# A change to a kernel

A Trainium2 kernel in raw Bass. Each change is traced through the code before it is run; then its result is given, and at the end why.

## The inputs

From the reference program:

~~~python
kernel_name = 'mk_decoder_preln_d1_seqx_r8_1812f3'
~~~

The reference program's inputs, by name, type and shape:

~~~text
x: float32 [8, 128, 512]
ctx_4096: float32 [8, 128, 512]
pos_BxS2: int32 [8, 128]
mask_BxSxS2_ik0: int32 [8, 128, 128]
L0_attn_Wq: float32 [512, 512]
L0_attn_Wk: float32 [512, 128]
L0_attn_Wv: float32 [512, 128]
L0_attn_Wo: float32 [512, 512]
L0_xattn_Wq: float32 [512, 4096]
L0_xattn_Wk: float32 [512, 1024]
L0_xattn_Wv: float32 [512, 1024]
L0_xattn_Wo: float32 [4096, 512]
L0_ffn_router_weight: float32 [64, 512]
L0_ffn_router_bias: float32 [64]
L0_ffn_expert_bias: float32 [64, 512]
~~~

## The kernel

This version passes the check below. Parts that the changes do not touch are left out, as marked.

~~~python
from contextlib import ExitStack
import math
import concourse.bass as bass
from concourse import mybir
F32 = mybir.dt.float32
F32R = mybir.dt.float32r
I32 = mybir.dt.int32
U32 = mybir.dt.uint32
ALU = mybir.AluOpType
ACT = mybir.ActivationFunctionType
AX = mybir.AxisListType
P = 128
NB = 8
E = 512
EC = E // P
NU = 8
UH = 4
NG = 8
GH = 4
SD = 16
XD = 128
MAXPOS = 512
SELF_SCALE = 1.0 / math.sqrt(SD)
CROSS_SCALE = 1.0 / math.sqrt(XD)
NEG = -float(2 ** 100)
BIG = 3.0e38
EPS = 1e-5
NE = 64
TOP = 8
RING = 4
VZ = 9 * SD
HALF_TOK = 4 * P
def decoder(nc, x, ctx, pos, mask, wq_s, wk_s, wv_s, wo_s, wq_x, wk_x, wv_x, wo_x,
            router_w, router_b, expert_b, c_ident, c_causal, c_rope_self, c_rope_cross, c_rows, out):
    k_dram = nc.dram_tensor("k_cross", (NG, XD, NB * P), F32, kind="Internal").ap()
    v_dram = nc.dram_tensor("v_cross", (NB, P, NG * XD), F32, kind="Internal").ap()
    with ExitStack() as whole:
        def sem(name):
            return whole.enter_context(nc.semaphore(name))
        def keep(name, shape, dt=F32):
            return whole.enter_context(nc.sbuf_tensor(name, shape, dt))
        bank = [whole.enter_context(nc.psum_tensor(f"bank{i}", [P, 512], F32)) for i in range(8)]
        ident = keep("ident", [P, P])
        X = keep("X", [P, NB, E])
# ... lines 45 to 61 left out
        def one(name, shape, dt=F32):
            return first.enter_context(nc.sbuf_tensor(name, shape, dt))
# ... lines 64 to 98 left out
        def two(name, shape, dt=F32):
            return second.enter_context(nc.sbuf_tensor(name, shape, dt))
# ... lines 101 to 110 left out
        Q = two("Q", [P, GH, NB * P])
# ... lines 112 to 118 left out
        def three(name, shape, dt=F32):
            return third.enter_context(nc.sbuf_tensor(name, shape, dt))
# ... lines 121 to 169 left out
        xn3_ready, xn3T_ps, xn3T_ready = sem("xn3_ready"), sem("xn3T_ps"), sem("xn3T_ready")
        rwT_ps, rwT_ready, lg_ps, ffn_step = sem("rwT_ps"), sem("rwT_ready"), sem("lg_ps"), sem("ffn_step")
        lsh_ready, wd_ready = sem("lsh_ready"), sem("wd_ready")
        lex_done, wdT_ps, wdT_ready = sem("lex_done"), sem("wdT_ps"), sem("wdT_ready")
        mix_ps, fin_ready = sem("mix_ps"), sem("fin_ready")
        ONE, STORE_ONE = 1, 16
        sp_passed, dve_passed = sem("sp_passed"), sem("dve_passed")
        HALVES = [(half, slice(half * UH // 2, (half + 1) * UH // 2)) for half in range(2)]
        CROSS0 = NB * NU
        PIECES = [(half, head) for half in range(2) for head in range(GH)]
        LEAD = 7
        TURN_ROW = {2: 0, 3: 1, 4: 2, 5: 3, 6: 4, 7: 5}
        TURN_BANK = [7, 7, 7, 7, 7, 6, 5, 6]
        TABLE_ROWS = {2: (0, 2), 3: (2, 4), 4: (4, 6), 6: (6, 8)}
        BATCHES = [(0, 3), (3, 6), (6, 8)]
        MIX_BANK = [2, 3, 6, 2, 3, 6, 7, 0]
        def piece_at(slot):
            n = slot + LEAD
            return (0, n) if n < 8 else (1, n - 8)
        def row(t, b):
            return t[:, bass.ds(b, 1), :].rearrange("p o n -> p (o n)")
        def as_read(t):
            return t.bitcast(F32)
# ... lines 193 to 198 left out
        SELF_W, KEY_W, VALUE_W = 3, 7, 11
        POOL_W = (3, 5, 7)
        places = [ring[:, 0:2, :], ring[:, 2:4, :], vx[:].rearrange("p (i n) -> p i n", i=2), kxT[:], kxr[:],
                  wo1[:, 0:2, :], wo1[:, 2:4, :]]
        def wait_for_split(engine, n):
            by_pool = len([k for k in POOL_W if k < n])
            engine.wait_ge(weight_l, n - by_pool)
            if by_pool:
                engine.wait_ge(pool_weight_l, by_pool)
        def loaded(k):
            return places[k % len(places)].rearrange("p i n -> p (i n)").rearrange("p (c n) -> p c n",
                                                                                   c=weights1[k][3])
# ... lines 211 to 232 left out
            def cross_weights(g, u):
                if u < GH:
                    source = wq_x[:, bass.ds(g * (GH * XD) + u * XD, XD)].rearrange("(c p) n -> p c n", p=P)
                    to = ring[:, u % RING, :].rearrange("p (c n) -> p c n", c=EC)
                else:
                    source = wo_x[bass.ds(g * (GH * XD) + (u - GH) * XD, XD), :]
                    to = ring[:, u % RING, :]
                sp.dma_start(to, source).then_inc(ring_in[u % RING], 16)
# ... lines 241 to 293 left out
        def _(pool):
# ... lines 295 to 306 left out
            def normalise(i, n, read):
                pool.wait_ge(pT_ps, ONE + read)
                for half, h in HALVES:
                    pool.wait_ge(rsum_ready, ONE + 2 * n + half + 1)
                    nc.gpsimd.tensor_tensor(probs[:, i, h], exps[:, i, h],
                                            rsums[:, i, h].unsqueeze(2).to_broadcast([P, UH // 2, P]), ALU.mult)\
                        .then_inc(prob_ready, 1)
            def query_sum(r):
                pool.wait_ge(qab_done, ONE + r + 1)
                pool.wait_ge(qT_ps, ONE + r)
                by_group = "p (g j d) -> p g j d"
                nc.gpsimd.tensor_tensor(qr[:].rearrange("p (j g d) -> p g j d", j=GH, g=NG),
                                        qa[:].rearrange(by_group, g=NG, j=GH), qb[:].rearrange(by_group, g=NG, j=GH),
                                        ALU.add).then_inc(qr_ready, 1)
            def spread_keys_high(r):
                pool.wait_ge(kT_hs, ONE + r + 1)
                pool.wait_ge(s_ready, ONE + r * NU)
                nc.gpsimd.tensor_tensor(kTz_h[:], as_read(kT_h[:]).unsqueeze(1).to_broadcast([P, NG, P]),
                                        rows[:].unsqueeze(2).to_broadcast([P, NG, P]), ALU.mult).then_inc(kTz_hs, 1)
            def cross_key_sum(r, i):
                pool.wait_ge(kxab_done, ONE + 2 * r + i + 1)
                pool.wait_ge(kxT_ps, ONE + 2 * r)
                nc.gpsimd.tensor_tensor(kxr[:, i], kxa[:], kxb[:], ALU.add).then_inc(kxr_ready, 1)
            def self_slot(r, u, last):
                n = r * NU + u
                if u == 6 and not last:
                    spread_keys_high(r + 1)
                if not last or u + 1 < NU:
                    normalise((u + 1) % 2, n + 1, n)
                if u < 2:
                    cross_key_sum(r, u)
                if u == 2 and not last:
                    query_sum(r + 1)
            def split_pool(ks):
                for k in ks:
                    pool.wait_ge(weight_h, k + 1)
                    high, part = weights1[k][0:2]
                    nc.gpsimd.tensor_tensor(part, loaded(k), as_read(high), ALU.subtract).then_inc(pool_weight_l, 1)
# ... lines 345 to 368 left out
            def rotary_sum(m, half, head, i):
                pool.wait_ge(rope_ab, ONE + m + 1)
                nc.gpsimd.tensor_tensor(Q[:, head, half * HALF_TOK:(half + 1) * HALF_TOK], ra[:, i], rb[:, i],
                                        ALU.add).then_inc(q_ready, 1)
# ... lines 373 to 378 left out
            def group(g, i, last):
                for b in range(NB):
                    n = CROSS0 + g * NU + b
                    if not last:
                        split_low(g + 1, 1 - i, b)
                    if b + 2 < NB or not last:
                        normalise(b % 2, n + 2, n + 1)
                    ahead, k = piece_at(b)
                    if not (ahead and last):
                        half, head = PIECES[k]
                        pool.wait_ge(s_ready, ONE + CROSS0 + (g + ahead - 1) * NU + half * 4 + 4)
                        rotary_sum(g * 8 + LEAD + b, half, head, (LEAD + b) % 2)
                    if last and b == 2:
                        pool.wait_ge(qp_done, ONE + NG * 8)
                        pool.wait_ge(rope_ab, ONE + NG * 8)
                        pool.wait_ge(prob_ready, ONE + 2 * (n + 3))
                        nc.gpsimd.memset(wdT[NE:P, :], 0.0).then_inc(rest_zero, 1)
                        pool.wait_ge(rest_zero, 1)
                        nc.gpsimd.memset(eb[NE:P, :], 0.0).then_inc(rest_zero, 1)
                        pool.wait_ge(rest_zero, 2)
# ... lines 399 to 404 left out
        def _(act):
            for started in (v_hs, xnT_hs, cxT_hs, v_taken, v_ready, vx_ready, qT_hs, kT_hs, kxT_ready, exp_done, pT_ready,
                            at_ready, oT_hs, ring_h):
                act.sem_inc(started, ONE)
            def spread_of(first_row, end_row, measured):
                act.wait_ge(mv_done, measured)
                nc.scalar.activation(spread[:, first_row:end_row], mean_var[:, first_row:end_row, 1], ACT.Sqrt,
                                     bias=eps[:, 0:1]).then_inc(spread_done, 1)
            loads = [0]
            def load_table(function):
                n = loads[0]
                loads[0] += 1
                nc.scalar.activation(unused[:, n:n + 1], eps[:], function)
            def exponentials(i, n, used):
                act.wait_ge(prob_ready, ONE + 2 * used)
                for half, heads in HALVES:
                    act.wait_ge(masked, ONE + 2 * n + half + 1)
                    for h in range(heads.start, heads.stop):
                        last = nc.scalar.activation(exps[:, i, h, :], neg_scores[:, i, h, :], ACT.Exp,
                                                    bias=neg_max[:, i, h:h + 1], scale=-1.0,
                                                    accum_out=sums[:, i, h:h + 1])
                    last.then_inc(exp_done, 1)
            def take_probsT(i, n, used, ps):
                act.wait_ge(pT_ps, ONE + n + 1)
                act.wait_ge(av_done, ONE + used)
                nc.scalar.copy(probsT[:, i], ps[:].rearrange("p (h q) -> p h q", h=UH)).then_inc(pT_ready, 1)
            def split_high1(ks):
                for k in ks:
                    act.wait_ge(weight_in[k], 16 * len(weights1[k][2]))
                    nc.scalar.copy(weights1[k][0], loaded(k)).then_inc(weight_h, 1)
            def take_xnT(r):
                act.wait_ge(xnT_ps, ONE + r + 1)
                act.wait_ge(kv_ps, ONE + r)
                nc.scalar.copy(xnT_h[:], bank[7][:].rearrange("p (c t) -> p c t", c=EC)).then_inc(xnT_hs, 1)
            def take_v(r):
                act.wait_ge(kv_ps, ONE + r + 1)
                act.wait_ge(kab_done, ONE + r + 1)
                act.wait_ge(v_ready, ONE + r)
                nc.scalar.copy(vs[:], bank[6][:, P:2 * P]).then_inc(v_taken, 1)
            def place_v(r):
                act.wait_ge(v_taken, ONE + r + 1)
                act.wait_ge(av_done, ONE + r * NU)
                nc.scalar.copy(vz[:].rearrange("p (g c) -> p g c", c=VZ)[:, :, 0:SD],
                               vs[:].rearrange("p (g d) -> p g d", d=SD)).then_inc(v_ready, 1)
            def take_kT(r):
                act.wait_ge(kT_ps, ONE + r + 1)
                act.wait_ge(kTz_hs, ONE + r)
                nc.scalar.copy(kT_h[:], bank[6][:, 0:P]).then_inc(kT_hs, 1)
            def take_qT(r):
                act.wait_ge(qT_ps, ONE + r + 1)
                act.wait_ge(s_ready, ONE + r * NU)
                nc.scalar.copy(qT_h[:], bank[7][:].rearrange("p (j t) -> p j t", j=GH)).then_inc(qT_hs, 1)
            def take_cxT(r):
                act.wait_ge(cxT_ps, ONE + r + 1)
                act.wait_ge(vx_ps, ONE + 2 * r)
                nc.scalar.copy(cxT_h[:], bank[5][:].rearrange("p (c t) -> p c t", c=EC)).then_inc(cxT_hs, 1)
            def take_kxT(r, i):
                act.wait_ge(kxT_ps, ONE + 2 * r + i + 1)
                wait_for_split(act, VALUE_W)
                act.wait_ge(kv_stored, STORE_ONE + 32 * r)
                nc.scalar.copy(kxT[:, 4 * i:4 * i + 4, :], bank[5 + i][:].rearrange("p (g t) -> p g t", g=4))\
                    .then_inc(kxT_ready, 1)
            def take_vx(r, i):
                act.wait_ge(vx_ps, ONE + 2 * r + i + 1)
                nc.scalar.copy(vx[:, i * 512:(i + 1) * 512], bank[5][:]).then_inc(vx_ready, 1)
            def take_attention(r):
                act.wait_ge(av_done, ONE + r * NU + NU)
                act.wait_ge(o_ps, ONE + r)
                nc.scalar.copy(atT[:], bank[4][:].rearrange("p (j t) -> p j t", j=GH)).then_inc(at_ready, 1)
            def self_slot(r, u, last):
                n = r * NU + u
                take_probsT(u % 2, n, r * NU + max(u - 1, 0), bank[2 + u % 2])
                if u == 6 and not last:
                    take_qT(r + 1)
                if u == 7:
                    take_attention(r)
                if not last or u + 1 < NU:
                    exponentials((u + 1) % 2, n + 1, n)
                if u == 1 and not last:
                    take_xnT(r + 1)
                if u == 3:
# ... lines 486 to 494 left out
                if u == 6:
                    take_vx(r, 1)
                if u == 7 and not last:
                    place_v(r + 1)
                    take_cxT(r + 1)
            act.wait_ge(eps_set, 1)
            load_table(ACT.Sqrt)
            spread_of(0, 1, 1)
            take_cxT(0)
            split_high1(range(0, 2))
# ... lines 505 to 507 left out
            take_kT(0)
            spread_of(1, NB, NB)
            load_table(ACT.Exp)
            take_qT(0)
            act.wait_ge(vz_zero, 1)
# ... lines 513 to 526 left out
                    to = wq_h[:, u].rearrange("p c n -> p (c n)")
                    if not first_group:
                        act.wait_ge(qp_done, ONE + g * 8 - 8 + 5 + u)
                else:
                    to = wo_h[:, i, u - GH, :]
                    if not first_group:
                        act.wait_ge(y_done, ONE + g * NU - NU)
                nc.scalar.copy(to, piece).then_inc(ring_h, 1)
            def values_high(g, i):
                act.wait_ge(kv_in, 32 * (g + 1))
                nc.scalar.copy(v_h[:, i], v_in[:]).then_inc(v_hs, 1)
            def take_xn2T(b):
                act.wait_ge(xn2T_ps, b + 1)
                nc.scalar.copy(xn2T_h[:, :, b * P:(b + 1) * P],
                               bank[TURN_BANK[b]][:].rearrange("p (c t) -> p c t", c=EC)).then_inc(xn2T_hs, 1)
            for u in range(1, NU):
                self_slot(NB - 1, u, True)
                if u == 1:
                    load_table(ACT.Sqrt)
                    spread_of(0, NB - 1, 2 * NB - 1)
                    load_table(ACT.Exp)
                    act.wait_ge(kv_ps, ONE + NB)
                    act.wait_ge(kx_ps, ONE + 2 * NB)
                if u in TURN_ROW:
                    take_xn2T(TURN_ROW[u])
                if u in TABLE_ROWS:
                    a, z = TABLE_ROWS[u]
                    act.wait_ge(tab_ps, z // 2)
                    nc.scalar.copy(table[:, :, a * P:z * P], bank[6][:].rearrange("p (i t) -> p i t", i=2))\
                        .then_inc(tab_ready, 1)
                if u in (3, 4, 5, 6):
                    split_high(0, 0, u - 3, True)
            take_xn2T(6)
            load_table(ACT.Sqrt)
            spread_of(NB - 1, NB, 2 * NB)
            load_table(ACT.Exp)
            act.wait_ge(x1_ready, ONE + NB)
            act.wait_ge(kv_stored, STORE_ONE + 32 * NB)
            for u in range(GH, GH + 2):
                split_high(0, 0, u, True)
            take_xn2T(NB - 1)
            values_high(0, 0)
            for u in range(GH + 2, 8):
                split_high(0, 0, u, True)
            for u in range(2):
                exponentials(u, CROSS0 + u, CROSS0 + u - 1)
            def copy_rows(k):
                for b in range(*BATCHES[k]):
                    act.wait_ge(xn3T_ps, b + 1)
                    nc.scalar.copy(xn3T[:, :, b * P:(b + 1) * P],
                                   bank[b % 2][:].rearrange("p (c t) -> p c t", c=EC)).then_inc(xn3T_ready, 1)
            def router_exponentials(k):
                a, z = BATCHES[k]
                act.wait_ge(lsh_ready, k + 1)
                nc.scalar.activation(lex[:, a:z, :], lsh[:, a:z, :], ACT.Exp).then_inc(lex_done, 1)
            def copy_weights(k):
                a, z = BATCHES[k]
                act.wait_ge(wdT_ps, k + 1)
                nc.scalar.copy(wdT[0:NE, a * P:z * P], bank[4][0:NE, 0:(z - a) * P]).then_inc(wdT_ready, 1)
            def group(g, i, last):
                for b in range(NB):
                    n = CROSS0 + g * NU + b
                    act.wait_ge(pT_ps, ONE + n + 1)
                    act.wait_ge(av_done, ONE + n)
                    nc.scalar.copy(pT_h[:], bank[4][:].rearrange("p (h q) -> p h q", h=UH)).then_inc(pT_ready, 1)
                    act.wait_ge(av_done, ONE + n + 1)
                    act.wait_ge(y_done, ONE + g * NU + b)
                    nc.scalar.copy(oT_h[:], bank[6][:].rearrange("p (h q) -> p h q", h=GH)).then_inc(oT_hs, 1)
                    if last and b == 4:
                        copy_rows(0)
                    if b + 2 < NB or not last:
                        exponentials(b % 2, n + 2, n + 1)
                    if not last:
                        split_high(g + 1, 1 - i, b)
                        if b == 3:
                            act.wait_ge(av_done, ONE + CROSS0 + g * NU)
                            values_high(g + 1, 1 - i)
                        continue
                    if b == 2:
                        act.wait_ge(rwT_ps, 1)
                        nc.scalar.copy(rwT[:], bank[5][:, 0:EC * NE].rearrange("p (c n) -> p c n", c=EC))\
                            .then_inc(rwT_ready, 1)
                    if b in (3, 6):
                        spread_of(*BATCHES[b // 3 - 1], 2 * NB + b)
                        load_table(ACT.Exp)
                    if b == 5:
                        router_exponentials(0)
                    if b == 7:
                        copy_rows(1)
                        router_exponentials(1)
                        copy_weights(0)
            with act.Fori(0, NG // 2 - 1) as g2:
                for i in range(2):
                    group(g2 * 2 + i, i, False)
            group(NG - 2, 0, False)
            group(NG - 1, 1, True)
            load_table(ACT.Sqrt)
            spread_of(*BATCHES[2], 3 * NB)
            load_table(ACT.Exp)
            copy_rows(2)
            copy_weights(1)
            router_exponentials(2)
            copy_weights(2)
        @block.vector
        def _(dve):
            for started in (v_ls, pT_ls, xn_ready, xnT_ls, cxT_ls, qab_done, kab_done, kr_ready, kxab_done, kT_ls, kTz_ls, qT_ls,
                            masked, rsum_ready, x1_ready, rope_ab, oT_ls, acc_done):
                dve.sem_inc(started, ONE)
            nc.vector.memset(eps[:], EPS).then_inc(eps_set, 1)
            def statistics(b, n):
                nc.vector.bn_stats(stats[:, 0, :], row(X, b)).then_inc(stats_done, 1)
                dve.wait_ge(stats_done, n + 1)
                dve.sem_inc(dve_passed)
                nc.vector.bn_aggr(one_row[:], stats[:, 0, :]).then_inc(aggr_done, 1)
                dve.wait_ge(aggr_done, n - NB + 1)
                dve.sem_inc(dve_passed)
                nc.vector.tensor_copy(row(mean_var, b), one_row[:]).then_inc(mv_done, 1)
                dve.wait_ge(mv_done, n + 1)
            def invert_spread(n, first_row=0, end_row=NB):
                dve.wait_ge(spread_done, n + 1)
                nc.vector.reciprocal(rstd[:, first_row:end_row], spread[:, first_row:end_row]).then_inc(rstd_done, 1)
                dve.wait_ge(rstd_done, n + 1)
            def normed(to, b):
                return nc.vector.tensor_scalar(to, row(X, b), row(mean_var, b)[:, 0:1], rstd[:, bass.ds(b, 1)],
                                               ALU.subtract, ALU.mult)
            def mask_scores(i, n, used, ps, added, scale):
                dve.wait_ge(s_ready, ONE + n + 1)
                dve.wait_ge(exp_done, ONE + 2 * used)
                dve.sem_inc(dve_passed)
                for half, heads in HALVES:
                    for h in range(heads.start, heads.stop):
                        last = nc.vector.tensor_tensor_reduce(
                            out=neg_scores[:, i, h, :], in0=ps[:, h * P:(h + 1) * P], in1=added, scale=-scale,
                            scalar=BIG, op0=ALU.add, op1=ALU.min, accum_out=neg_max[:, i, h:h + 1])
                    last.then_inc(masked, 1)
            def invert_sums(i, n):
                for half, h in HALVES:
                    dve.wait_ge(exp_done, ONE + 2 * n + half + 1)
                    nc.vector.reciprocal(rsums[:, i, h], sums[:, i, h]).then_inc(rsum_ready, 1)
            def rotate(to_a, to_b, src, heads, width, cos, sin_low, sin_high):
                half = width // 2
                v, a, b_ = (t.rearrange("p (h d) -> p h d", d=width) for t in (src, to_a, to_b))
                nc.vector.tensor_tensor(a, v, cos.unsqueeze(1).to_broadcast([P, heads, width]), ALU.mult)
                nc.vector.tensor_tensor(b_[:, :, 0:half], v[:, :, half:width],
                                        sin_low.unsqueeze(1).to_broadcast([P, heads, half]), ALU.mult)
                return nc.vector.tensor_tensor(b_[:, :, half:width], v[:, :, 0:half],
                                               sin_high.unsqueeze(1).to_broadcast([P, heads, half]), ALU.mult)
            def low(to, ps, high):
                return nc.vector.tensor_tensor(to, ps, as_read(high), ALU.subtract)
            def split_low1(ks):
                for k in ks:
                    if k in POOL_W:
                        continue
                    dve.wait_ge(weight_h, k + 1)
                    high, part = weights1[k][0:2]
                    low(part, loaded(k), high).then_inc(weight_l, 1)
            def norm_row(r):
                dve.wait_ge(xnT_ps, ONE + r)
                normed(xn[:], r).then_inc(xn_ready, 1)
            def low_xnT(r):
                dve.wait_ge(xnT_hs, ONE + r + 1)
                low(xnT_l[:], bank[7][:].rearrange("p (c t) -> p c t", c=EC), xnT_h[:]).then_inc(xnT_ls, 1)
            def low_cxT(r):
                dve.wait_ge(cxT_hs, ONE + r + 1)
                low(cxT_l[:], bank[5][:].rearrange("p (c t) -> p c t", c=EC), cxT_h[:]).then_inc(cxT_ls, 1)
            def rotate_q(r):
                dve.wait_ge(q_ps, ONE + r + 1)
                dve.wait_ge(qr_ready, ONE + r)
                rotate(qa[:], qb[:], bank[7][:], E // SD, SD, rope_s[:, 0:SD], rope_s[:, SD:SD + 8],
                       rope_s[:, SD + 8:2 * SD]).then_inc(qab_done, 1)
# ... lines 697 to 704 left out
            def rotate_kx(r, i):
                dve.wait_ge(kx_ps, ONE + 2 * r + i + 1)
                dve.wait_ge(kxr_ready, ONE + 2 * r + i)
                tab = row(rope_x, r)
                rotate(kxa[:], kxb[:], bank[5 + i][:], 4, XD, tab[:, 0:128], tab[:, 192:256], tab[:, 128:192])\
                    .then_inc(kxab_done, 1)
            def low_kT(r):
                dve.wait_ge(kT_hs, ONE + r + 1)
                dve.wait_ge(kTz_ls, ONE + r)
                low(kT_l[:], bank[6][:, 0:P], kT_h[:]).then_inc(kT_ls, 1)
            def spread_keys_low(r):
                dve.wait_ge(kT_ls, ONE + r + 1)
                dve.wait_ge(s_ready, ONE + r * NU)
                nc.vector.tensor_tensor(kTz_l[:], kT_l[:].unsqueeze(1).to_broadcast([P, NG, P]),
                                        rows[:].unsqueeze(2).to_broadcast([P, NG, P]), ALU.mult).then_inc(kTz_ls, 1)
            def low_qT(r):
                dve.wait_ge(qT_hs, ONE + r + 1)
                low(qT_l[:], bank[7][:].rearrange("p (j t) -> p j t", j=GH), qT_h[:]).then_inc(qT_ls, 1)
            def add_attention(r):
                dve.wait_ge(o_ps, ONE + r + 1)
                nc.vector.tensor_tensor(row(X, r), bank[7][:], row(X, r), ALU.add).then_inc(x1_ready, 1)
                dve.wait_ge(x1_ready, ONE + r + 1)
                dve.sem_inc(dve_passed)
                statistics(r, r + NB)
            def self_slot(r, u, last, first=False):
                n = r * NU + u
                if not last or u + 1 < NU:
                    mask_scores((u + 1) % 2, n + 1, n, bank[(u + 1) % 2], causal[:], SELF_SCALE)
                if u == 0 and not first:
                    add_attention(r - 1)
                if u == 1 and not last:
                    norm_row(r + 1)
                if u == 6 and not last:
                    spread_keys_low(r + 1)
                    low_qT(r + 1)
# ... lines 740 to 762 left out
            def first_statistics(rows):
                for b in rows:
                    dve.wait_ge(x_in[b], 16)
                    nc.vector.bn_stats(stats[:, b, :], X[:, b, :]).then_inc(stats_done, 1)
                dve.wait_ge(stats_done, rows[-1] + 1)
                for b in rows:
                    nc.vector.bn_aggr(mean_var[:, b, :], stats[:, b, :]).then_inc(mv_done, 1)
                dve.wait_ge(mv_done, rows[-1] + 1)
# ... lines 771 to 796 left out
            def norm2(b):
                if b >= 2:
                    dve.wait_ge(xn2T_ps, b - 1)
                normed(xn2[:, b % 2], b).then_inc(xn2_ready, 1)
            def low_xn2T(b):
                dve.wait_ge(xn2T_hs, b + 1)
                t = slice(b * P, (b + 1) * P)
                low(xn2T_l[:, :, t], bank[TURN_BANK[b]][:].rearrange("p (c t) -> p c t", c=EC), xn2T_h[:, :, t])\
                    .then_inc(xn2T_ls, 1)
# ... lines 806 to 827 left out
            def values_low(g, i):
                dve.wait_ge(v_hs, ONE + g + 1)
                low(v_l[:, i], v_in[:], v_h[:, i]).then_inc(v_ls, 1)
# ... lines 831 to 847 left out
            def step(ins):
                steps[0] += 1
                ins.then_inc(ffn_step, 1)
                dve.wait_ge(ffn_step, steps[0])
            def norm_rows(k):
                invert_spread(4 + k, *BATCHES[k])
                for b in range(*BATCHES[k]):
                    normed(xn3[:, b, :], b).then_inc(xn3_ready, 1)
            def route_logits(k):
                a, z = BATCHES[k]
                wide = [P, z - a, NE]
                dve.wait_ge(lg_ps, k + 1)
                step(nc.vector.tensor_tensor(lg[:, a:z], bank[5][:, a * NE:z * NE].rearrange("p (b n) -> p b n", n=NE),
                                             rb_row[:].unsqueeze(1).to_broadcast(wide), ALU.add))
                step(nc.vector.tensor_reduce(lmax[:, a:z], lg[:, a:z], AX.X, ALU.max))
                nc.vector.tensor_tensor(lsh[:, a:z], lg[:, a:z], lmax[:, a:z].unsqueeze(2).to_broadcast(wide),
                                        ALU.subtract).then_inc(lsh_ready, 1)
            def route_scores(k):
                a, z = BATCHES[k]
                wide = [P, z - a, NE]
                dve.wait_ge(lex_done, k + 1)
                step(nc.vector.tensor_reduce(lsum[:, a:z], lex[:, a:z], AX.X, ALU.add))
                step(nc.vector.reciprocal(lrs[:, a:z], lsum[:, a:z]))
                step(nc.vector.tensor_tensor(lsc[:, a:z], lex[:, a:z], lrs[:, a:z].unsqueeze(2).to_broadcast(wide),
                                             ALU.mult))
            def route_top(k):
                a, z = BATCHES[k]
                for b in range(a, z):
                    last = nc.vector.max(top[:, b, :], lsc[:, b, :])
                step(last)
                for b in range(a, z):
                    last = nc.vector.match_replace(out=cut[:, b, :], in_to_replace=top[:, b, :],
                                                   in_values=lsc[:, b, :], imm_value=-1.0)
                step(last)
                nc.vector.scalar_tensor_tensor(out=wd[:, a:z], in0=cut[:, a:z], scalar=0.0, in1=lsc[:, a:z],
                                               op0=ALU.is_lt, op1=ALU.mult).then_inc(wd_ready, 1)
                dve.wait_ge(wd_ready, k + 1)
                step(nc.vector.tensor_reduce(wsum[:, a:z], wd[:, a:z], AX.X, ALU.add))
            def add_own(k):
                for b in range(*BATCHES[k]):
                    last = nc.vector.scalar_tensor_tensor(out=X[:, b, :], in0=xn3[:, b, :], scalar=wsum[:, b:b + 1],
                                                          in1=X[:, b, :], op0=ALU.mult, op1=ALU.add)
                step(last)
            def finish(k):
                for b in range(*BATCHES[k]):
                    dve.wait_ge(mix_ps, b + 1)
                    if k < 2:
                        nc.vector.tensor_tensor(X[:, b, :], bank[MIX_BANK[b]][:], X[:, b, :], ALU.add)\
                            .then_inc(fin_ready, 1)
                    else:
                        nc.vector.scalar_tensor_tensor(out=X[:, b, :], in0=xn3[:, b, :], scalar=wsum[:, b:b + 1],
                                                       in1=bank[MIX_BANK[b]][:], op0=ALU.mult, op1=ALU.add)\
                            .then_inc(fin_ready, 1)
            def add_output(g, b):
                dve.wait_ge(y_done, ONE + g * NU + b + 1)
                dve.wait_ge(acc_done, ONE + g * NU + b)
                nc.vector.tensor_tensor(X[:, b, :], bank[7][:], X[:, b, :], ALU.add).then_inc(acc_done, 1)
            def last_output(b):
                add_output(NG - 1, b)
                dve.wait_ge(acc_done, ONE + (NG - 1) * NU + b + 1)
                statistics(b, 2 * NB + b)
            def group(g, i, last):
                for b in range(NB):
                    n = CROSS0 + g * NU + b
                    dve.wait_ge(pT_ready, ONE + n + 1)
                    dve.wait_ge(av_done, ONE + n)
                    low(pT_l[:], bank[4][:].rearrange("p (h q) -> p h q", h=UH), pT_h[:]).then_inc(pT_ls, 1)
                    if b + 2 < NB or not last:
                        mask_scores(b % 2, n + 2, n + 1, bank[2 + b % 2], bias[:, (b + 2) % NB, :], CROSS_SCALE)
                    if last and b:
                        last_output(b - 1)
                    dve.wait_ge(oT_hs, ONE + g * NU + b + 1)
                    dve.wait_ge(y_done, ONE + g * NU + b)
                    low(oT_l[:], bank[6][:].rearrange("p (h q) -> p h q", h=GH), oT_h[:]).then_inc(oT_ls, 1)
                    ahead, k = piece_at(b)
                    if not (ahead and last):
                        m = g * 8 + LEAD + b
                        rotate_piece(m, PIECES[k][0], (LEAD + b) % 2, m - 1)
                    if b + 2 < NB or not last:
                        invert_sums(b % 2, n + 2)
                    if b == 3 and not last:
                        values_low(g + 1, 1 - i)
                    if last and b == 3:
                        dve.wait_ge(qp_done, ONE + NG * 8)
                        norm_rows(0)
                    if last and b == 5:
                        dve.wait_ge(ffn_in, 48)
                        route_logits(0)
                        route_scores(0)
                    if last and b == 7:
                        add_own(0)
                    if last and b == 6:
                        route_top(0)
                        norm_rows(1)
                    if last and b == 7:
                        route_logits(1)
                        route_scores(1)
                    if not last:
                        add_output(g, b)
            with dve.Fori(0, NG // 2 - 1) as g2:
                for i in range(2):
                    group(g2 * 2 + i, i, False)
            group(NG - 2, 0, False)
            group(NG - 1, 1, True)
            last_output(NB - 1)
            norm_rows(2)
            route_top(1)
            add_own(1)
            finish(0)
            route_logits(2)
            route_scores(2)
            route_top(2)
            finish(1)
            finish(2)
        @block.tensor
        def _(pe):
            for started in (xnT_ps, cxT_ps, q_ps, kv_ps, kx_ps, vx_ps, qT_ps, kT_ps, kxT_ps, o_ps, s_ready, pT_ps,
                            av_done, qp_done, y_done):
                pe.sem_inc(started, ONE)
            def transpose_chunks(ps, src, n=4):
                for c in range(n):
                    last = nc.tensor.transpose(ps[:, c * P:(c + 1) * P], src[:, c * P:(c + 1) * P], ident[:])
                return last
            def product(ps, lhsT, rhs):
                for c in range(EC):
                    last = nc.tensor.matmul(ps, lhsT(c), rhs(c), start=(c == 0), stop=(c == EC - 1))
                return last
            def product3(ps, terms, first=True, final=True):
                for t, (a_h, a_l, b_h, b_l) in enumerate(terms):
                    nc.tensor.matmul(ps, a_h, b_l, start=(first and t == 0), stop=False)
                    nc.tensor.matmul(ps, a_h, b_h, start=False, stop=False)
                    last = nc.tensor.matmul(ps, a_l, b_h, start=False, stop=(final and t == len(terms) - 1))
                return last
            def transpose_probs(i, n, ps):
                pe.wait_ge(prob_ready, ONE + 2 * n + 2)
                for h in range(UH):
                    last = nc.tensor.transpose(ps[:, h * P:(h + 1) * P], probs[:, i, h, :], ident[:])
                last.then_inc(pT_ps, 1)
            def turn_context(r):
                pe.wait_ge(ctx_in_, 16 * r + 16)
                pe.wait_ge(vx_ready, ONE + 2 * r)
                transpose_chunks(bank[5], cx).then_inc(cxT_ps, 1)
            def turn_x(r, added):
                pe.wait_ge(xn_ready, ONE + r + 1)
                pe.wait_ge(x1_ready, ONE + added)
                transpose_chunks(bank[7], xn).then_inc(xnT_ps, 1)
            def make_q(r):
                pe.wait_ge(xnT_hs, ONE + r + 1)
                pe.wait_ge(xnT_ls, ONE + r + 1)
                product3(bank[7][:], [(xnT_h[:, c, :], xnT_l[:, c, :], wq1_h[:, c, :], wq1_l[:, c, :])
                                      for c in range(EC)]).then_inc(q_ps, 1)
            def make_kv(r):
                pe.wait_ge(kxab_done, ONE + 2 * r)
                product3(bank[6][:, 0:2 * P], [(xnT_h[:, c, :], xnT_l[:, c, :], wkv1_h[:, c, :], wkv1_l[:, c, :])
                                               for c in range(EC)]).then_inc(kv_ps, 1)
            def turn_k(r):
                pe.wait_ge(kr_ready, ONE + r + 1)
                pe.wait_ge(v_taken, ONE + r + 1)
                nc.tensor.transpose(bank[6][:, 0:P], kr[:], ident[:]).then_inc(kT_ps, 1)
            def turn_q(r):
                pe.wait_ge(qr_ready, ONE + r + 1)
                transpose_chunks(bank[7], qr).then_inc(qT_ps, 1)
            def make_kx(r, i):
                if i == 0:
                    pe.wait_ge(cxT_hs, ONE + r + 1)
                    pe.wait_ge(cxT_ls, ONE + r + 1)
                else:
                    pe.wait_ge(kT_ls, ONE + r + 1)
                    pe.wait_ge(kxT_ready, ONE + 2 * r)
                n = slice(i * 512, (i + 1) * 512)
                product3(bank[5 + i][:], [(cxT_h[:, c, :], cxT_l[:, c, :], wk2_h[:, c, n], wk2_l[:, c, n])
                                          for c in range(EC)]).then_inc(kx_ps, 1)
            def make_vx(r, i, part=range(EC)):
                if i == 0:
                    wait_for_split(pe, VALUE_W)
                    pe.wait_ge(kxT_ready, ONE + 2 * r + 1)
                else:
                    pe.wait_ge(vx_ready, ONE + 2 * r + 1)
# ... lines 1026 to 1030 left out
            def turn_kx(r, i):
                pe.wait_ge(kxr_ready, ONE + 2 * r + i + 1)
                transpose_chunks(bank[5 + i], kxr[:, i]).then_inc(kxT_ps, 1)
            def scores(u):
                j, g = u // 2, slice(4 * (u % 2), 4 * (u % 2) + 4)
                product3(bank[u % 2][:], [(qT_h[:, j, :], qT_l[:, j, :], kTz_h[:, g, :], kTz_l[:, g, :])])\
                    .then_inc(s_ready, 1)
            def wait_for_row(r):
                for ready in (qT_hs, qT_ls, kTz_hs, kTz_ls):
                    pe.wait_ge(ready, ONE + r + 1)
            def self_slot(r, u, last, fill=None):
# ... lines 1042 to 1046 left out
                if u == 1:
                    make_kx(r, 1)
                    if not last:
                        turn_x(r + 1, r)
                if u == 2 and not last:
                    make_q(r + 1)
                if u == 3:
# ... lines 1054 to 1070 left out
                if u == 6:
                    make_vx(r, 1, range(1, EC))
                if u == 7 and not last:
                    turn_context(r + 1)
                if fill:
# ... lines 1076 to 1120 left out
                    pe.wait_ge(xn2T_ls, b)
                if b == 5:
                    pe.wait_ge(tab_ready, NB // 2)
                if b == NB - 1:
                    pe.wait_ge(xn2T_ls, 6)
                pe.wait_ge(xn2_ready, b + 1)
                transpose_chunks(bank[TURN_BANK[b]], xn2[:, b % 2]).then_inc(xn2T_ps, 1)
            def turn_tables(a, z):
                if a:
                    pe.wait_ge(tab_ready, a // 2)
                else:
                    pe.wait_ge(kxab_done, ONE + 2 * NB)
                for i in range(2):
                    for b in range(a, z):
                        k = 2 * i + b - a
                        last = nc.tensor.transpose(bank[6][:, k * P:(k + 1) * P], rope_x[:, b, i * P:(i + 1) * P],
                                                   ident[:])
                last.then_inc(tab_ps, 1)
            def last_row_fill(u):
                if u in TURN_ROW:
                    turn_xn2(TURN_ROW[u])
                if u in TABLE_ROWS:
                    if u == 6:
                        pe.wait_ge(kxT_ready, ONE + 2 * NB)
                    turn_tables(*TABLE_ROWS[u])
                if u == 7:
                    pe.wait_ge(vx_ready, ONE + 2 * NB)
                    turn_xn2(6)
            for u in range(1, NU):
                self_slot(NB - 1, u, True, last_row_fill)
            pe.wait_ge(x1_ready, ONE + NB)
            pe.wait_ge(tab_ready, NB // 2)
            pe.wait_ge(xn2T_ls, NB // 2)
            def make_piece(m, g, half, head, i, rotated, part=range(EC)):
                pe.wait_ge(ring_l, ONE + g * 8 + head + 1)
                pe.wait_ge(rope_ab, ONE + rotated)
                t = slice(half * HALF_TOK, (half + 1) * HALF_TOK)
                last = product3(bank[i][:], [(wq_h[:, head, c, :], wq_l[:, head, c, :], xn2T_h[:, c, t],
                                              xn2T_l[:, c, t]) for c in part],
                                first=(part[0] == 0), final=(part[-1] == EC - 1))
                if part[-1] == EC - 1:
                    last.then_inc(qp_done, 1)
            def cross_scores(n, g, b, i):
                pe.wait_ge(masked, ONE + 2 * n - 2)
                pe.wait_ge(kv_in, 32 * (g + 1))
                pe.wait_ge(q_ready, ONE + g * 8 + (b // 4) * 4 + 4)
                for h in range(GH):
                    last = nc.tensor.matmul(bank[2 + b % 2][:, h * P:(h + 1) * P], Q[:, h, b * P:(b + 1) * P],
                                            k_g[:, i, b * P:(b + 1) * P], start=True, stop=True)
                last.then_inc(s_ready, 1)
            for m in range(LEAD):
                if m == 3:
                    turn_xn2(NB - 1)
                if m == GH:
                    pe.wait_ge(xn2T_ls, NB)
                make_piece(m, 0, *PIECES[m], m % 2, max(m - 1, 0))
                if m in (4, 5):
                    cross_scores(CROSS0 + m - 4, 0, m - 4, 0)
            def turn_rows(k):
                for b in range(*BATCHES[k]):
                    pe.wait_ge(xn3_ready, b + 1)
                    if b >= 2:
                        pe.wait_ge(xn3T_ready, b - 1)
                    transpose_chunks(bank[b % 2], xn3[:, b, :]).then_inc(xn3T_ps, 1)
            def logits(k):
                for b in range(*BATCHES[k]):
                    pe.wait_ge(xn3T_ready, b + 1)
                    last = product(bank[5][:, b * NE:(b + 1) * NE], lambda c: xn3T[:, c, b * P:(b + 1) * P],
                                   lambda c: rwT[:, c, :])
                last.then_inc(lg_ps, 1)
            def turn_weights(k):
                a, z = BATCHES[k]
                pe.wait_ge(wd_ready, k + 1)
                if k:
                    pe.wait_ge(wdT_ready, k)
                for b in range(a, z):
                    last = nc.tensor.transpose(bank[4][0:NE, (b - a) * P:(b - a + 1) * P], wd[:, b, :], ident[:])
                last.then_inc(wdT_ps, 1)
            def place_residual(b):
                nc.tensor.matmul(bank[MIX_BANK[b]][:], ident[:], X[:, b, :], start=True, stop=False)
            def mix(k):
                pe.wait_ge(wdT_ready, k + 1)
                for b in range(*BATCHES[k]):
                    if b in (3, 4, 5):
                        pe.wait_ge(fin_ready, b - 2)
                    nc.tensor.matmul(bank[MIX_BANK[b]][:], wdT[:, b * P:(b + 1) * P], eb[:], start=(k < 2),
                                     stop=True).then_inc(mix_ps, 1)
            def cross_output(g, i, b):
                pe.wait_ge(ring_l, ONE + (g + 1) * 8)
                pe.wait_ge(oT_hs, ONE + g * NU + b + 1)
                pe.wait_ge(acc_done, ONE + g * NU + b)
                for h in range(GH):
                    nc.tensor.matmul(bank[7][:], oT_h[:, h, :], wo_l[:, i, h, :], start=(h == 0), stop=False)
                    nc.tensor.matmul(bank[7][:], oT_h[:, h, :], wo_h[:, i, h, :], start=False, stop=False)
                pe.wait_ge(oT_ls, ONE + g * NU + b + 1)
                for h in range(GH):
                    last = nc.tensor.matmul(bank[7][:], oT_l[:, h, :], wo_h[:, i, h, :], start=False,
                                            stop=(h == GH - 1))
                last.then_inc(y_done, 1)
            def group(g, i, last_group):
                for b in range(NB):
                    n = CROSS0 + g * NU + b
                    pe.wait_ge(pT_ready, ONE + n)
                    transpose_probs(b % 2, n, bank[4])
                    if b + 2 < NB:
                        cross_scores(n + 2, g, b + 2, i)
                    elif not last_group:
                        cross_scores(n + 2, g + 1, b + 2 - NB, 1 - i)
                    if last_group and b:
                        cross_output(g, i, b - 1)
                    ahead, k = piece_at(b)
                    made = not (ahead and last_group)
                    m = g * 8 + LEAD + b
                    if made:
                        half, head = PIECES[k]
                        make_piece(m, g + ahead, half, head, (LEAD + b) % 2, m - 1, range(0, 1))
                    pe.wait_ge(pT_ready, ONE + n + 1)
                    pe.wait_ge(v_ls, ONE + g + 1)
                    pe.wait_ge(oT_ls, ONE + g * NU + b)
                    nc.tensor.matmul(bank[6][:], v_h[:, i, b, :], pT_h[:], start=True, stop=False)
                    nc.tensor.matmul(bank[6][:], v_l[:, i, b, :], pT_h[:], start=False, stop=False)
                    pe.wait_ge(pT_ls, ONE + (n - CROSS0) + 1)
                    nc.tensor.matmul(bank[6][:], v_h[:, i, b, :], pT_l[:], start=False, stop=True)\
                        .then_inc(av_done, 1)
                    if made:
                        make_piece(m, g + ahead, half, head, (LEAD + b) % 2, m - 1, range(1, EC))
                    if last_group and b == 2:
                        pe.wait_ge(ffn_in, 48)
                        for c in range(EC):
                            last = nc.tensor.transpose(bank[5][:, c * NE:(c + 1) * NE], rw[:, c * P:(c + 1) * P],
                                                       ident[0:NE, 0:NE])
                        last.then_inc(rwT_ps, 1)
                    if last_group and b == 4:
                        turn_rows(0)
                    if last_group and b == 5:
                        pe.wait_ge(rwT_ready, 1)
                        logits(0)
                    if last_group and b == 7:
                        turn_rows(1)
                        logits(1)
                    if not last_group:
                        cross_output(g, i, b)
            with pe.Fori(0, NG // 2 - 1) as g2:
                for i in range(2):
                    group(g2 * 2 + i, i, False)
            group(NG - 2, 0, False)
            group(NG - 1, 1, True)
            cross_output(NG - 1, 1, NB - 1)
            turn_weights(0)
            pe.wait_ge(rest_zero, 2)
            mix(0)
            pe.wait_ge(acc_done, ONE + NG * NU)
            place_residual(6)
            turn_rows(2)
            turn_weights(1)
            logits(2)
            place_residual(7)
            mix(1)
            turn_weights(2)
            mix(2)
def constants():
    import numpy as np
    f = np.float32
    steps = np.arange(P, dtype=f)
    inv = (f(1) / f(500000.0) ** (np.arange(0, SD, 2, dtype=f) / f(SD))).astype(f)
    angle = (steps[:, None] * inv[None, :]).astype(f)
    c, s = np.cos(angle), np.sin(angle)
    rope_self = np.concatenate([c, c, -s, s], 1).astype(f)
    inv = (f(1) / f(10000.0) ** (np.arange(0, XD, 2, dtype=f) / f(XD))).astype(f)
    angle = (np.arange(MAXPOS, dtype=f)[:, None] * inv[None, :]).astype(f)
    c, s = np.cos(angle), np.sin(angle)
    rope_cross = np.concatenate([c, c, s, -s], 1).astype(f)
    causal = np.where(np.triu(np.ones((P, P), bool), 1), f(NEG), f(0)).astype(f)
    rows = (np.arange(P)[:, None] // SD == np.arange(NG)[None, :]).astype(f)
    return {"c_ident": np.eye(P, dtype=f), "c_causal": causal, "c_rope_self": rope_self,
            "c_rope_cross": rope_cross, "c_rows": rows}
_INS = ["x", "ctx_4096", "pos_BxS2", "mask_BxSxS2_ik0", "L0_attn_Wq", "L0_attn_Wk", "L0_attn_Wv", "L0_attn_Wo",
        "L0_xattn_Wq", "L0_xattn_Wk", "L0_xattn_Wv", "L0_xattn_Wo", "L0_ffn_router_weight", "L0_ffn_router_bias",
        "L0_ffn_expert_bias"]
def kernel(**inputs):
    import numpy as _np
    import concourse.bacc as _bacc
    from concourse import mybir as _mybir
    from concourse.bass_utils import run_bass_kernel_spmd as _run
    nc = _bacc.Bacc("TRN2", target_bir_lowering=False, num_devices=1)
    arrays, args = {}, []
    for name, a in [(n, inputs[n]) for n in _INS] + list(constants().items()):
        a = _np.ascontiguousarray(_np.transpose(a) if name == "pos_BxS2" else a)
        arrays[f"in_{name}"] = a
        args.append(nc.dram_tensor(f"in_{name}", a.shape, _mybir.dt.from_np(a.dtype), kind="ExternalInput").ap())
    args.append(nc.dram_tensor("out_0", (NB, P, E), F32, kind="ExternalOutput").ap())
    decoder(nc, *args)
    r = _run(nc, [arrays], core_ids=[0])
    return r.results[0]["out_0"]
~~~

## The check

Each version is built for the chip and then run in the instruction-level simulator with its race detector on. The run must end, and the outputs must be finite and agree with the reference within bounds. A version can fail by a data race, a semaphore race, a deadlock, NaN or inf, wrong values, a read of memory that it has not written, or a refusal by the build. The simulator fills memory that was never written with NaN and refuses most reads of bytes that still belong to an earlier tile.

## Change 1, to the kernel above

~~~diff
--- before.py
+++ after.py
@@ -589,10 +589,13 @@
                     act.wait_ge(pT_ps, ONE + n + 1)
                     act.wait_ge(av_done, ONE + n)
                     nc.scalar.copy(pT_h[:], bank[4][:].rearrange("p (h q) -> p h q", h=UH)).then_inc(pT_ready, 1)
+                    if last and b in (4, 7):
+                        spread_of(*BATCHES[b // 3 - 1], 2 * NB + b - 1)
+                        load_table(ACT.Exp)
                     act.wait_ge(av_done, ONE + n + 1)
                     act.wait_ge(y_done, ONE + g * NU + b)
                     nc.scalar.copy(oT_h[:], bank[6][:].rearrange("p (h q) -> p h q", h=GH)).then_inc(oT_hs, 1)
-                    if last and b == 4:
+                    if last and b == 5:
                         copy_rows(0)
                     if b + 2 < NB or not last:
                         exponentials(b % 2, n + 2, n + 1)
@@ -606,24 +609,20 @@
                         act.wait_ge(rwT_ps, 1)
                         nc.scalar.copy(rwT[:], bank[5][:, 0:EC * NE].rearrange("p (c n) -> p c n", c=EC))\
                             .then_inc(rwT_ready, 1)
-                    if b in (3, 6):
-                        spread_of(*BATCHES[b // 3 - 1], 2 * NB + b)
-                        load_table(ACT.Exp)
-                    if b == 5:
+                    if b == 6:
                         router_exponentials(0)
-                    if b == 7:
-                        copy_rows(1)
-                        router_exponentials(1)
-                        copy_weights(0)
             with act.Fori(0, NG // 2 - 1) as g2:
                 for i in range(2):
                     group(g2 * 2 + i, i, False)
             group(NG - 2, 0, False)
             group(NG - 1, 1, True)
+            copy_rows(1)
             load_table(ACT.Sqrt)
             spread_of(*BATCHES[2], 3 * NB)
+            copy_weights(0)
             load_table(ACT.Exp)
             copy_rows(2)
+            router_exponentials(1)
             copy_weights(1)
             router_exponentials(2)
             copy_weights(2)
@@ -927,21 +926,16 @@
                         invert_sums(b % 2, n + 2)
                     if b == 3 and not last:
                         values_low(g + 1, 1 - i)
-                    if last and b == 3:
+                    if last and b == 4:
                         dve.wait_ge(qp_done, ONE + NG * 8)
                         norm_rows(0)
-                    if last and b == 5:
+                    if last and b == 6:
                         dve.wait_ge(ffn_in, 48)
                         route_logits(0)
                         route_scores(0)
                     if last and b == 7:
-                        add_own(0)
-                    if last and b == 6:
+                        norm_rows(1)
                         route_top(0)
-                        norm_rows(1)
-                    if last and b == 7:
-                        route_logits(1)
-                        route_scores(1)
                     if not last:
                         add_output(g, b)
             with dve.Fori(0, NG // 2 - 1) as g2:
@@ -951,12 +945,15 @@
             group(NG - 1, 1, True)
             last_output(NB - 1)
             norm_rows(2)
+            route_logits(1)
+            route_scores(1)
             route_top(1)
-            add_own(1)
+            add_own(0)
             finish(0)
             route_logits(2)
             route_scores(2)
             route_top(2)
+            add_own(1)
             finish(1)
             finish(2)
         @block.tensor
@@ -1183,6 +1180,8 @@
                         pe.wait_ge(xn3T_ready, b - 1)
                     transpose_chunks(bank[b % 2], xn3[:, b, :]).then_inc(xn3T_ps, 1)
             def logits(k):
+                if k:
+                    pe.wait_ge(lsh_ready, k)
                 for b in range(*BATCHES[k]):
                     pe.wait_ge(xn3T_ready, b + 1)
                     last = product(bank[5][:, b * NE:(b + 1) * NE], lambda c: xn3T[:, c, b * P:(b + 1) * P],
@@ -1250,14 +1249,11 @@
                             last = nc.tensor.transpose(bank[5][:, c * NE:(c + 1) * NE], rw[:, c * P:(c + 1) * P],
                                                        ident[0:NE, 0:NE])
                         last.then_inc(rwT_ps, 1)
-                    if last_group and b == 4:
+                    if last_group and b == 5:
                         turn_rows(0)
-                    if last_group and b == 5:
+                    if last_group and b == 6:
                         pe.wait_ge(rwT_ready, 1)
                         logits(0)
-                    if last_group and b == 7:
-                        turn_rows(1)
-                        logits(1)
                     if not last_group:
                         cross_output(g, i, b)
             with pe.Fori(0, NG // 2 - 1) as g2:
@@ -1266,15 +1262,17 @@
             group(NG - 2, 0, False)
             group(NG - 1, 1, True)
             cross_output(NG - 1, 1, NB - 1)
+            turn_rows(1)
+            logits(1)
             turn_weights(0)
+            turn_rows(2)
+            logits(2)
             pe.wait_ge(rest_zero, 2)
             mix(0)
             pe.wait_ge(acc_done, ONE + NG * NU)
             place_residual(6)
-            turn_rows(2)
+            place_residual(7)
             turn_weights(1)
-            logits(2)
-            place_residual(7)
             mix(1)
             turn_weights(2)
             mix(2)
~~~

### Trace

1. Hunks in order.
- ACT `group`: at b 4 and 7 of the last group, `spread_of` and `load_table(ACT.Exp)` sit after the pT_h copy (mean_var, spread, spread_done, mv_done). `copy_rows(0)` moves from b 4 to b 5 (banks 0/1, xn3T).
- ACT: the b 3/6 spreads go; `router_exponentials(0)` moves from b 5 to b 6; the b 7 block goes. The tail gains `copy_rows(1)`, `copy_weights(0)` and `router_exponentials(1)`.
- DVE `group`: `norm_rows(0)` at b 4, route_logits/route_scores(0) at b 6, `norm_rows(1)` then `route_top(0)` at b 7.
- DVE tail: route_logits/scores(1) after `norm_rows(2)`; `add_own(0)` and `add_own(1)` later.
- PE `logits`: new `pe.wait_ge(lsh_ready, k)` for k > 0.
- PE `group`: `turn_rows(0)` at b 5, `logits(0)` at b 6.
- PE tail: turn_rows(1), logits(1), turn_weights(0), turn_rows(2), logits(2), mix(0), both residuals, turn_weights(1), mix(1), turn_weights(2), mix(2).

2. Do the mv_done numbers match the rows? Statistics for row b reach mv_done 2*8+b+1. At ACT b=4 the wait is 16+4-1 = 19, so rows 0..2 are in; `BATCHES[4//3-1]` is (0,3). At b=7 it is 22, rows 0..5, and the batch is (3,6). Both exact. Row 6's `tensor_copy` may run beside the second spread, but it writes another row.

3. Can ACT block at b=4 before giving oT_hs for b=4? mv_done 19 comes from `last_output(2)` at DVE b=3, before DVE needs oT_hs of b=4. It needs y_done for output 2, issued by PE at b=3, which needs oT_hs and oT_ls of b=2. At b=7, 22 comes from `last_output(5)` at DVE b=6, with output 5 issued at PE b=6. No cycle.

4. spread_done: the earlier calls number four ((0,1), (1,8), (0,7), (7,8)), so the new ones give 5, 6, 7. `invert_spread(4 + k)` waits 5, 6, 7. DVE b=4 and b=7 run norm_rows after oT_hs of the same b, which ACT raises after its spread. The count of `load_table` calls is unchanged, so `unused[:, n:n+1]` keeps its range.

5. b=5. PE `turn_rows(0)` waits xn3_ready 1..3 (DVE b=4), and for row 2 xn3T_ready 1. ACT's `copy_rows(0)` at b=5 stands after waits on av_done of b=5 and y_done ONE+56+5, output 4; PE issued both before turn_rows(0). So row 0 is copied, xn3T_ready becomes 1, and row 2 goes to bank 0. ACT then reaches `exponentials` for b=7, which DVE's `invert_sums` at b=5 awaits; DVE's low pT_l and last_output(4) stand before that wait, so PE is not starved. Banks 0/1: in the last group only b=0 makes a piece, and norm_rows(0) waits `qp_done` NG*8. The body of rotate_piece is left out; its DVE place precedes norm_rows as before.

6. b=6. PE `logits(0)` waits rwT_ready (ACT b=2) and xn3T_ready 3 (ACT b=5). DVE's `lg_ps` wait comes after it raised pT_ls and oT_ls of b=6, and the latest output needed before it is output 5, issued at PE b=6. lsh_ready 1 lets ACT's `router_exponentials(0)` run, which ACT reaches after oT_hs of b=6. lex_done 1 frees DVE. Closed.

7. b=7. PE has no extra block; its transposes need prob_ready of b=7, from DVE b=5's invert_sums. DVE's norm_rows(1) brings xn3_ready to 6; route_top(0) gives wd_ready 1, reading lsc that route_scores(0) stepped.

8. Tail, run by hand.
- PE cross_output(7) needs acc_done through output 6 (DVE b=7). DVE `last_output(7)` follows, mv_done 24.
- PE turn_rows(1): rows 3, 4, 5 in banks 1, 0, 1 with xn3T_ready 2, 3, 4. ACT copy_rows(1) is its next item and serves 4.
- ACT spread (7), DVE norm_rows(2), xn3_ready 8. PE logits(1): lsh_ready 1 is held, xn3T_ready 6; lg_ps 2.
- PE turn_weights(0), ACT copy_weights(0), wdT_ready 1. PE turn_rows(2), ACT copy_rows(2), xn3T_ready 8.
- DVE route_logits(1): lsh_ready 2. PE `logits(2)` waits lsh_ready 2, met without needing PE again. ACT router_exponentials(1), lex_done 2, DVE route_top(1), wd_ready 2, then `finish(0)` waits mix_ps 1..3, which PE's mix(0) gives.
- PE residuals, turn_weights(1) (wd_ready 2, wdT_ready 1), ACT copy_weights(1), mix(1) with fin_ready 1..3. ACT router_exponentials(2): DVE route_logits(2) has lg_ps 3 already. DVE route_top(2), wd_ready 3, then add_own(1), finish(1) on mix_ps 6; PE turn_weights(2), ACT copy_weights(2), mix(2), finish(2). All ends.

9. Does PE write bank 5 under a DVE read? The Trainium skill's PSUM page makes any TensorE write beside a VectorE read in one bank × quadrant a collision, disjoint columns included. route_logits(0) reads bank 5 under `step`, which waits for completion before lsh_ready rises; logits(1) waits lsh_ready 1 and logits(2) waits 2. Nothing overlaps.

10. Other banks. Bank 4 for turn_weights(0): the readers of b=7 (ACT pT_h, DVE pT_l) precede oT_hs and oT_ls, which cross_output(7) awaited; later turns wait `wdT_ready, k`. Bank 6 for mix(0) row 2: its readers raised those same two. Banks 2/3: last masks were for b=7 at DVE b=5, ahead of the oT_ls waits. Bank 7 residual: after acc_done ONE+NG*NU. Bank 0 for place_residual(7): row 6 was copied, since logits(2) waited xn3T_ready 8, and row 7 used bank 1.

11. Does anything clear has_written between `place_residual` (start=True, stop=False) and mix(2), which has start False? Between them PE writes banks 4, 2, 3, 6 only. The sums in banks 7 and 0 survive. logits start flags in bank 5 clear bits, never data, and each 64-column group is finished before the next.

12. Same-engine DVE reads, which the vector page says need a wait. add_own(0) reads wsum (stepped) and xn3 rows 0..2: PE awaited xn3_ready before the logits whose lg_ps DVE awaited. add_own(1) and finish(2) have lg_ps 2 and 3 likewise. add_own ends in `step`, before finish reads X. X rows 0..5 are never read by PE; X rows 6 and 7 are overwritten only after mix_ps 7 and 8.

13. Moved accesses and unseen storage. The xn3, xn3T, lg, lex and wdT writes that the change touches move later relative to the attention's buffers, or stay after its end, so an overlay in the left-out allocations gains no earlier writer. lex, lsh, lsc, wd and wdT are sliced per batch, so reordering batches overwrites nothing. fin_ready still rises in row order 0..7 for the stores, which are left out and unchanged.

14. Weighing: no cycle, no miscounted wait and no unordered bank access was found. The riskiest new access is logits(1)/(2) writing bank 5 near DVE's reads, closed by `pe.wait_ge(lsh_ready, k)`; next is turn_rows(2) and logits(2) moved ahead of mix(0), closed by step 8. The forecast is a pass, with a small remainder for left-out lines.

Verdict before the run: it passes the check (chance of passing: 92 in 100).

### Result

The version passed the check.

## Why change 1 passed

A near version failed with a data race:

~~~text
PsumBankConflict: PSUM bank conflict (core 0): PE WRITE(bank5) and the earlier DVE READ(bank5) both use PSUM bank 5, partitions 0-31, and nothing orders them: the earlier instruction is DVE instruction #1958 and engine PE is only synchronized with DVE instructions through #1957.
Prior Instruction I-4190 : DVE TensorTensor wait:S[lg_ps]>=2 out=[dt.float32@lg_set+192:[[512, 128], [1, 192]]] in=[dt.float32@bank5_set+192:[[512, 128], [1, 192]], dt.float32@rb_row_set:[[64, 128], [0, 3], [1, 64]]] op=AluOpType.add  update:S[ffn_step]++1
[cut]
~~~

From that version to this one:

~~~diff
--- before.py
+++ after.py
@@ -618,7 +618,7 @@
             group(NG - 1, 1, True)
             copy_rows(1)
-            copy_weights(0)
             load_table(ACT.Sqrt)
             spread_of(*BATCHES[2], 3 * NB)
+            copy_weights(0)
             load_table(ACT.Exp)
             copy_rows(2)
@@ -944,5 +944,4 @@
             group(NG - 2, 0, False)
             group(NG - 1, 1, True)
-            add_own(0)
             last_output(NB - 1)
             norm_rows(2)
@@ -950,4 +949,5 @@
             route_scores(1)
             route_top(1)
+            add_own(0)
             finish(0)
             route_logits(2)
@@ -1181,4 +1181,6 @@
                     transpose_chunks(bank[b % 2], xn3[:, b, :]).then_inc(xn3T_ps, 1)
             def logits(k):
+                if k:
+                    pe.wait_ge(lsh_ready, k)
                 for b in range(*BATCHES[k]):
                     pe.wait_ge(xn3T_ready, b + 1)
~~~

The tightest place is PE's `logits(2)`. The change moves it ahead of `mix(0)` and `turn_weights(1)`, so it can run while DVE is still in `route_logits(1)`. That function reads bank 5 columns 192 to 383, and `logits(2)` writes columns 384 to 511 of the same bank.

In the near version `logits(2)` waited only for `xn3T_ready` 7 and 8. ACT's `copy_rows(2)` gives these without `route_logits(1)`. The message names the DVE TensorTensor with `lg_ps` >= 2 reading `bank5_set+192`, which is the first instruction of `route_logits(1)`. The cut text does not print the PE write, but it must be `logits(2)`: the read waits for `lg_ps` 2, so `logits(1)` is complete, and `logits(2)` is the only later bank 5 write by PE.

The added `pe.wait_ge(lsh_ready, k)` closes this. The other lines that differ move `copy_weights(0)` and `add_own(0)`, and neither move makes PE wait for that read before `logits(2)`. With k = 2 it needs the second `lsh_ready` increment, and DVE issues that instruction only after two `step` waits, the first on the bank read itself. The wait cannot deadlock, since `route_logits(1)` needs only `lg_ps` 2, raised by `logits(1)`.

Before the change, `turn_weights(1)` stood before `logits(2)`, and its `wd_ready` 2 follows that read. The deciding rule comes from the message and the PSUM skill page: disjoint columns of one bank × quadrant still conflict, so the read must be ordered before the write.

On a chip. No chip run of this version is shown, and a pass in the simulator leaves that open.

The trace in hindsight. The forecast was right. Step 9 decided it: `lsh_ready` 1 and 2 put each DVE read of bank 5 before the next PE write. For `logits(1)` the wait is redundant, since `xn3_ready` 4 comes from `norm_rows(1)`, after `route_logits(0)`; the wait at k = 2 is the needed one. Step 8 rightly shows that this wait closes no cycle.

One slip is in step 12: "overwritten only after mix_ps 7 and 8". `last_output(6)` and `last_output(7)` also write X rows 6 and 7, earlier, and `acc_done` at ONE + 64 orders those before the residual matmuls. The conclusion stands.

Step 5 rests on the left-out `rotate_piece`, step 13 on unseen allocations and stores. The pass settles these doubts for the simulator only.

To carry over. When a matmul group is moved earlier past other PE work, list the waits it used to stand behind and check that one still follows the other engine's last read of that PSUM bank, even where the columns are disjoint.
